# A change to a kernel

A Trainium2 kernel in raw Bass. Each change is traced through the code before it is run; then its result is given, and at the end why.

## The inputs

From the reference program:

~~~python
kernel_name = 'mk_lm_tower_d1_tok_ids512_r4_940e83'
~~~

The reference program's inputs, by name, type and shape:

~~~text
x: int32 [2, 2048]
L0_tok_embed_table: float32 [8000, 128]
L0_tok_conv_w: float32 [128, 3]
L0_tok_gamma: float32 [128]
L0_tok_beta: float32 [128]
L0_attn_ln1_w: float32 [128]
L0_attn_ln1_b: float32 [128]
L0_attn_in_proj_w: float32 [4, 512, 128]
L0_attn_conv_w: float32 [4, 256, 4]
L0_attn_conv_b: float32 [4, 256]
L0_attn_x_proj_w: float32 [4, 40, 256]
L0_attn_dt_proj_w: float32 [4, 256, 8]
L0_attn_dt_proj_b: float32 [4, 256]
L0_attn_A_log: float32 [4, 256, 16]
L0_attn_D_param: float32 [4, 256]
L0_attn_out_proj_w: float32 [4, 128, 256]
L0_attn_block_norm_w: float32 [4, 128]
L0_attn_norm_f_w: float32 [128]
L0_attn_ln2_w: float32 [128]
L0_attn_ln2_b: float32 [128]
L0_attn_fc1_w: float32 [512, 128]
L0_attn_fc1_b: float32 [512]
L0_attn_fc2_w: float32 [128, 512]
L0_attn_fc2_b: float32 [128]
L0_ffn_Wr: float32 [128, 8]
L0_ffn_br: float32 [8]
L0_ffn_W1: float32 [8, 128, 512]
L0_ffn_b1: float32 [8, 512]
L0_ffn_W2: float32 [8, 512, 128]
L0_ffn_b2: float32 [8, 128]
~~~

## The kernel

This version passes the check below. Parts that the changes do not touch are left out, as marked.

~~~python
from contextlib import ExitStack
import concourse.bass as bass
import numpy as np
from concourse import mybir
F32 = mybir.dt.float32
BF16 = mybir.dt.bfloat16
U32 = mybir.dt.uint32
ALU = mybir.AluOpType
ACT = mybir.ActivationFunctionType
AX = mybir.AxisListType.X
ds = bass.ds
P = 128
TC = 512
BATCH = 2
TOK = 4096
NCH = TOK // TC
CPB = NCH // BATCH
TT = TC // P
NL = 4
HV = 2
NS = 16
KC = 4
KT = 3
R = 8
DI = HV * P
UN = HV * NS
ITEMS = NL * NCH
E = 8
# ... lines 29 to 31 left out
SQRT_HALF = 0.5 ** 0.5
LOG_EXP = "natural_log_exp_and_others"
VEC = {}
_at = 0
for _name, _n in (("tok_w", KT), ("tok_gamma", 1), ("tok_beta", 1), ("ln1_w", 1), ("ln1_b", 1), ("norm_f", 1),
                  ("ln2_w", 1), ("ln2_b", 1), ("fc2_b", 1), ("block_norm", NL), ("fc1_b", HB),
                  ("conv_b", NL * HV), ("dt_b", NL * HV), ("D", NL * HV), ("b1", E * HB),
                  ("A", NL * HV * NS)):
    VEC[_name] = _at
    _at += _n
NVEC = _at
CON = {}
_at = 0
for _name, _n in (("ident", P), ("mean", P), ("center", P), ("pick", 2 * NS), ("keep", ITEMS), ("eps", 1), ("one", 1),
                  ("rank", E)):
    CON[_name] = _at
    _at += _n
# ... lines 49 to 59 stand in the diff
        one_round(k)
def later(k):
    return not isinstance(k, int) or k > 0
def lm_tower(nc, tok, embed, vec, con, win_x, win_z, conv_w, xproj, dtw, outw, fc1, fc2, wr, br, w1, w2, b2, out):
    ctx = ExitStack()
    with ctx:
        def sb(name, shape, dt=F32):
            return ctx.enter_context(nc.sbuf_tensor(name, shape, dt))
        def sem(name):
            return ctx.enter_context(nc.semaphore(name))
        psum = ctx.enter_context(nc.psum_tensor("banks", [P, 8, TC], F32))
        def bank(b):
            return psum[:, b, :]
        h0_d = nc.dram_tensor("h0_scratch", [NCH, P, TC], F32, kind="Internal").ap()
        s_d = nc.dram_tensor("s_scratch", [NCH, P, TC], F32, kind="Internal").ap()
        w_d = nc.dram_tensor("front_scratch", [NL, P, NW], F32, kind="Internal").ap()
        V = sb("V", [P, NVEC])
        Cn = sb("Cn", [P, NCON])
        r = sb("r", [P, NCH, TC])
        ident = Cn[:, CON["ident"]:CON["ident"] + P]
        meanw = Cn[:, CON["mean"]:CON["mean"] + P]
        center = Cn[:, CON["center"]:CON["center"] + P]
        eps = Cn[:, CON["eps"]:CON["eps"] + 1]
        one = Cn[:, CON["one"]:CON["one"] + 1]
        def v(name, k=0):
# ... lines 85 to 92 stand in the diff
        zs = sb("zs", [P, 2, HV, TC])
        stack = sb("stack", [96, 2, TC], BF16)
        pick = sb("pick", [96, 2 * NS, P], BF16)
        wf = sb("wf", [P, NW])
        wo = sb("wo", [P, HV, P])
        hn = sb("hn", [P, KC - 1 + TC])
        h_init = sb("h_init", [P, HV, NS])
        sq = sb("sq", [P, TC])
        lnv = sb("lnv", [P, TC])
        rstd = sb("rstd", [P, TC])
        xd = sb("xd", [P, TC])
        rest = sb("rest", [96, TC])
        mid = sb("mid", [96, TC], BF16)
        ea = sb("ea", [P, HV, TC])
        pos = sb("pos", [P, HV, TC])
        w1p = sb("w1p", [P, HV, TC])
        lg = sb("lg", [P, HV, TC])
        small = sb("small", [P, HV, TC])
        small_pos = sb("small_pos", [P, HV, TC])
        yt = sb("yt", [P, TC])
        yz = sb("yz", [P, HV, TC])
# ... lines 114 to 125 left out
        g_tok = h_ring[:, 0:4, :].rearrange("p (s t) c -> p s (t c)", s=2)[:, :, 0:TT * P]
        idx = sb("idx", [P, TOK // P], U32)
        emb = [h_ring[:, 4 + 2 * s:6 + 2 * s, :].rearrange("p a b -> p (a b)")[:, 0:KT - 1 + TC] for s in range(2)]
        ta = [h_ring[:, 8 + s, :] for s in range(2)]
        tb = [h_ring[:, 10 + s, :] for s in range(2)]
        s_sq = [h_ring[:, 12 + s, :] for s in range(2)]
        s_rs = [h_ring[:, 14 + s, :] for s in range(2)]
        s_ln = [decay[:, s, :] for s in range(2)]
        s_y = [decay[:, 2 + s, :] for s in range(2)]
        s_h0 = [prod[:, s, :] for s in range(2)]
        s_s = [prod[:, 2 + s, :] for s in range(2)]
        wx_all = c_all[:, :, :].rearrange("p a b -> p (a b)")[:, 0:NL * DI].rearrange("p (l d) -> p l d", l=NL)
        cw_all = c_all[:, :, :].rearrange("p a b -> p (a b)")[:, NL * DI:NL * DI * (1 + KC)]
        cw_all = cw_all.rearrange("p (l k d) -> p l k d", l=NL, k=KC)
        with nc.Block() as block:
            @block.sync
            def _(sp):
# ... lines 143 to 147 left out
                for l in range(NL):
                    sp.wait_ge(w_zero, l + 1)
                    sp.dma_start(wf[:, W_Z:W_Z + DI], win_z[:, l, :]).then_inc(w_out, 16)
                    for h in range(HV):
                        for rep in range(3):
                            sp.dma_start(wf[:, W_X + h * P + 32 * rep:W_X + h * P + 32 * rep + 32],
                                         xproj[l, :, h, R:R + 2 * NS]).then_inc(w_out, 16)
                        sp.dma_start(wf[:, W_X + h * P + 96:W_X + h * P + 96 + R], xproj[l, :, h, 0:R]).then_inc(w_out, 16)
                    sp.dma_start(wf[96:96 + R, W_DT:W_DT + DI], dtw[l, :, :]).then_inc(w_out, 16)
                    sp.wait_ge(w_out, (11 * l + 10) * 16)
                    sp.wait_ge(picked, l + 2)
                    sp.dma_start(w_d[l, :, :], wf[:, :]).then_inc(w_out, 16)
# ... lines 160 to 174 left out
            def _(pool):
                pool.memset(hn[:, :], 0.0)
# ... lines 177 to 189 left out
            def _(pe):
                pe.wait_ge(loaded, 32)
                def one_round(k):
                    for s in range(2):
                        pe.wait_ge(gathered[s], (k + 1) * 16 * TT)
                        for t in range(TT):
                            last = pe.transpose(bank(4 * s)[:, t * P:(t + 1) * P], g_tok[:, s, t * P:(t + 1) * P], ident)
                        last.then_inc(q0["turned"][s], 1)
                    for m, (src, ready, count) in enumerate(((ta, "tap2", k + 1), (s_h0, "h0_made", k + 1),
# ... lines 199 to 209 left out
            def _(act):
                act.preload_act_table_set(LOG_EXP)
                act.wait_ge(loaded, 32)
                a_all = V[:, VEC["A"]:VEC["A"] + NL * HV * NS]
                act.activation(a_all, a_all, ACT.Exp).then_inc(picked, 1)
                def one_round(k):
# ... lines 216 to 219 left out
                    for m in (1, 2, 3):
# ... lines 221 to 223 left out
                        for s in range(2):
# ... lines 225 to 227 left out
                            act.activation(s_rs[s], s_ln[s], ACT.Exp, scale=-0.5).then_inc(q0["rst"][s], 1)
# ... lines 229 to 242 left out
            def _(dve):
                dve.wait_ge(loaded, 32)
                pk = Cn[0:96, CON["pick"]:CON["pick"] + 2 * NS]
                dve.tensor_copy(pick[:, :, :], pk.unsqueeze(2).to_broadcast([96, 2 * NS, P]))
                dve.memset(wf[:, W_X:NW], 0.0).then_inc(w_zero, 1)
                dve.wait_ge(picked, 1)
                a_all = V[:, VEC["A"]:VEC["A"] + NL * HV * NS]
                dve.tensor_scalar(a_all, a_all, -1.0, None, ALU.mult)
                dve.wait_ge(folded, 32)
                for l in range(NL):
                    if l:
                        dve.wait_ge(neg_a, l)
                    src = wx_all[:, l, :].unsqueeze(1).to_broadcast([P, KC, DI])
                    dve.tensor_tensor(wf[:, 0:KC * DI].rearrange("p (k d) -> p k d", k=KC), src, cw_all[:, l, :, :],
                                      ALU.mult).then_inc(picked, 1)
# ... lines 258 to 263 left out
                def one_round(k):
# ... lines 265 to 269 left out
                    for s in range(2):
                        dve.wait_ge(q0["emb"][s], k + 1)
                        dve.wait_ge(q0["hist"][s], k + 1)
                        dve.tensor_scalar(ta[s], emb[s][:, 0:TC], v("tok_w", 0), None, ALU.mult)\
                           .then_inc(q0["tap0"][s], 1)
                        dve.wait_ge(q0["tap0"][s], k + 2)
                        dve.scalar_tensor_tensor(tb[s], emb[s][:, 1:1 + TC], v("tok_w", 1), ta[s], ALU.mult, ALU.add)\
                           .then_inc(q0["tap1"][s], 1)
                        dve.wait_ge(q0["tap1"][s], k + 1)
                        dve.scalar_tensor_tensor(ta[s], emb[s][:, 2:2 + TC], v("tok_w", 2), tb[s], ALU.mult, ALU.add)\
                           .then_inc(q0["tap2"][s], 1)
                    for m in (1, 2, 3):
                        for s in range(2):
# ... lines 283 to 286 left out
                            dve.tensor_tensor(s_s[s] if m == 2 else s_y[s], bank(4 * s + 1), s_rs[s], ALU.mult)\
# ... lines 288 to 297 left out
        xs_in = sem("xs_in")
# ... lines 299 to 312 left out
        bank_full = sem("bank_full")
        bank_free = sem("bank_free")
        b_full = sem("b_full")
        decay_in = sem("decay_in")
        c_in = sem("c_in")
        drive_in = sem("drive_in")
        scanned = sem("scanned")
        kept = sem("kept")
        prod_in = sem("prod_in")
        prod_used = sem("prod_used")
        yt_in = sem("yt_in")
        yz_in = sem("yz_in")
        o_full = sem("o_full")
        def col(t, k):
            return t[:, ds(k, 1)] if not isinstance(k, int) else t[:, k:k + 1]
        def par(t, i, h):
            return t[:, i % 2, h, :]
        def par2(t, i):
            return t[:, i % 2, :, :]
# ... lines 332 to 341 stand in the diff
                def load(j):
                    l = j // NCH
                    if not isinstance(j, int) or j > 0:
                        sp.wait_ge(bank_full, fill(j - 2, ("dt", 1)) + 1)
                    src = w_d[l, :, :]
                    sp.dma_start(wf[:, :], src).then_inc(front_in, 16)
                def load_out(j):
                    l = j // NCH
                    if not isinstance(j, int) or j > 0:
                        sp.wait_ge(o_full, j)
                    src = outw[l, :, :]
                    sp.dma_start(wo[:, :, :].rearrange("p h n -> p (h n)"), src).then_inc(out_in, 16)
                load(0)
                load_out(0)
                with sp.Fori(1, ITEMS) as j:
                    load(j)
                    load_out(j)
            @block.tensor
            def _(pe):
                def take(i, use):
                    f = fill(i, use)
                    if not isinstance(f, int) or f >= 2:
                        pe.wait_ge(bank_free, f - 1)
                def bring(i, u):
                    g = UN * i + u
                    h, n = (u % UN) // NS, u % NS
# ... lines 368 to 376 stand in the diff
                    take(i, use)
                    if n == 0:
                        pe.wait_ge(stack_in, j + 1)
                    pe.matmul(shared(i, use), pick[:, NS + n, :], par_s(j), start=True, stop=True)\
                      .then_inc(bank_full, 1)
                def add_up(i, u):
                    g, h, n = UN * i + u, u // NS, u % NS
                    if n == 0 and h == 0 and (not isinstance(i, int) or i > 0):
                        pe.wait_ge(yt_in, 2 * i - 1)
# ... lines 386 to 392 stand in the diff
                    for h in range(HV):
                        mm = pe.matmul(bank(Y[1]), wo[:, h, :], yz[:, h, :], start=(h == 0), stop=(h == HV - 1))
# ... lines 395 to 465 stand in the diff
            def _(act):
                def decays(i, u):
                    g, h, n = UN * i + u, (u % UN) // NS, u % NS
# ... lines 469 to 477 stand in the diff
                    if not isinstance(j, int) or j > 0:
                        act.wait_ge(prod_in, UN * (j - 1) + NS + n + 1)
                    act.activation(c_all[:, n, :], shared(i, use), ACT.Copy).then_inc(c_in, 1)
                    act.wait_ge(c_in, NS * j + n + 1)
                    act.sem_inc(bank_free, 1)
                def front(i, step):
                    j = i + 1
                    l = j // NCH
                    if step == "square":
                        act.wait_ge(r_ready, j + 1)
                        act.activation(sq[:, :], chunk(j), ACT.Square).then_inc(squared, 1)
                    elif step == "rstd":
                        act.wait_ge(bank_full, fill(i, ("stat", 0)) + 1)
                        act.activation(lnv[:, :], shared(i, ("stat", 0)), ACT.Ln, bias=eps).then_inc(bank_free, 1)
                        act.wait_ge(bank_free, fill(i, ("stat", 0)) + 1)
                        act.activation(rstd[:, :], lnv[:, :], ACT.Exp, scale=-0.5).then_inc(rstd_in, 1)
                    elif step in ("z0", "z1"):
                        h = int(step[1])
                        act.wait_ge(bank_full, fill(i, ("z", h)) + 1)
                        act.activation(ea[:, h, :], shared(i, ("z", h)), ACT.Copy).then_inc(bank_free, 1)
                    elif step == "silu":
                        if not isinstance(j, int) or j > 1:
                            act.wait_ge(yz_in, 2 * j - 2)
                        for h in range(HV):
                            act.wait_ge(bank_full, fill(i, ("x", h)) + 1)
                            act.activation(par(xs, j, h), shared(i, ("x", h)), ACT.Silu,
                                           bias=col(V, VEC["conv_b"] + l * HV + h)).then_inc(xs_in, 1)
                            act.wait_ge(xs_in, 2 * j + h + 1)
# ... lines 506 to 508 left out
                    elif step == "xd":
                        act.wait_ge(bank_full, fill(i, ("xd", 0)) + 1)
                        act.activation(xd[:, :], shared(i, ("xd", 0)), ACT.Copy).then_inc(xd_in, 1)
                        act.wait_ge(xd_in, j + 1)
                        act.sem_inc(bank_free, 1)
                    elif step in ("dt0", "dt1"):
                        h = int(step[2])
                        act.wait_ge(bank_full, fill(i, ("dt", h)) + 1)
                        if h == 0:
                            act.wait_ge(z_raw, j + 1)
                        dtb = col(V, VEC["dt_b"] + l * HV + h)
                        act.activation(ea[:, h, :], shared(i, ("dt", h)), ACT.Abs, bias=dtb).then_inc(abs_in, 1)
                        act.activation(pos[:, h, :], shared(i, ("dt", h)), ACT.Relu, bias=dtb).then_inc(bank_free, 1)
                    elif step == "exp":
                        act.wait_ge(abs_in, 2 * j + 2)
                        act.activation(ea[:, :, :], ea[:, :, :], ACT.Exp, scale=-1.0).then_inc(exp_in, 1)
                        act.wait_ge(exp_in, j + 1)
                        if not isinstance(j, int) or j > 0:
                            act.wait_ge(delta_in, j)
                        act.activation(small[:, :, :], ea[:, :, :], ACT.Square, scale=SQRT_HALF).then_inc(half_sq, 1)
# ... lines 529 to 555 stand in the diff
                body(ITEMS - 1, False, True)
            @block.vector
            def _(dve):
                def drive(i, u):
                    g, h = UN * i + u, (u % UN) // NS
# ... lines 561 to 570 stand in the diff
                    dve.wait_ge(drive_in, g + 1)
                    if not isinstance(g, int) or g >= NS:
# ... lines 573 to 579 stand in the diff
                    dve.wait_ge(scanned, UN * i + NS * (h + 1))
                    dve.tensor_scalar(h_init[:, h, :], h_ring[:, :, TC - 1:TC].rearrange("p n a -> p (n a)"),
                                      col(Cn, CON["keep"] + j), None, ALU.mult).then_inc(kept, 1)
                def gate(i, h):
                    dve.wait_ge(prod_used, UN * i + NS * (h + 1))
                    dve.scalar_tensor_tensor(yt[:, :], par(xs, i, h), col(V, VEC["D"] + (i // NCH) * HV + h),
                                             bank(Y[h]), ALU.mult, ALU.add).then_inc(yt_in, 1)
                    dve.wait_ge(yt_in, 2 * i + h + 1)
                    if h == 0 and (not isinstance(i, int) or i > 0):
                        dve.wait_ge(o_full, i)
                    dve.tensor_tensor(yz[:, h, :], yt[:, :], par(zs, i, h), ALU.mult).then_inc(yz_in, 1)
                def residual(i):
                    dve.wait_ge(o_full, i + 1)
                    dve.tensor_tensor(chunk(i), chunk(i), bank(Y[1]), ALU.add).then_inc(r_ready, 1)
                def front(i, step):
                    j = i + 1
                    l = j // NCH
                    if step == "hn":
                        if not isinstance(j, int) or j > 0:
                            dve.wait_ge(bank_full, fill(i - 1, ("x", 1)) + 1)
                        dve.tensor_scalar(hn[:, 0:KC - 1], hn[:, TC:TC + KC - 1], col(Cn, CON["keep"] + j), None,
                                          ALU.mult).then_inc(hist_in, 1)
                        dve.wait_ge(hist_in, j + 1)
                        dve.wait_ge(rstd_in, j + 1)
                        dve.scalar_tensor_tensor(hn[:, KC - 1:KC - 1 + TC], chunk(j), col(V, VEC["block_norm"] + l),
                                                 rstd[:, :], ALU.mult, ALU.mult).then_inc(hn_in, 1)
                    elif step == "hi":
                        dve.wait_ge(xd_in, j + 1)
                        dve.tensor_copy(par_s(j, 0, 96), xd[0:96, :]).then_inc(part_in, 1)
                    elif step == "rest":
                        dve.wait_ge(part_in, 3 * j + 1)
                        dve.tensor_tensor(rest[:, :], xd[0:96, :], par_s(j, 0, 96), ALU.subtract).then_inc(part_in, 1)
                    elif step == "mid":
                        dve.wait_ge(part_in, 3 * j + 2)
                        dve.tensor_copy(mid[:, :], rest[:, :]).then_inc(part_in, 1)
                    elif step == "lo":
                        dve.wait_ge(part_in, 3 * j + 3)
                        dve.tensor_copy(par_s(j, 32, 64), mid[32:64, :])
                        dve.tensor_tensor(par_s(j, 64, 96), rest[64:96, :], mid[64:96, :], ALU.subtract)\
                           .then_inc(stack_in, 1)
                    elif step == "plus":
                        dve.wait_ge(exp_in, j + 1)
                        dve.tensor_scalar(w1p[:, :, :], ea[:, :, :], 1.0, None, ALU.add).then_inc(plus_in, 1)
                    elif step == "err":
                        dve.wait_ge(ln_in, j + 1)
                        dve.scalar_tensor_tensor(w1p[:, :, :], w1p[:, :, :], -1.0, ea[:, :, :], ALU.add, ALU.subtract)\
                           .then_inc(err_in, 1)
                    elif step == "diff":
                        dve.wait_ge(base_in, j + 1)
                        dve.tensor_tensor(lg[:, :, :], lg[:, :, :], w1p[:, :, :], ALU.subtract).then_inc(soft, 1)
                    elif step == "choose":
                        dve.wait_ge(soft, 2 * j + 1)
                        dve.scalar_tensor_tensor(lg[:, :, :], ea[:, :, :], SMALL, lg[:, :, :], ALU.is_ge, ALU.mult)\
                           .then_inc(soft, 1)
                    elif step == "delta":
                        dve.wait_ge(soft, 2 * j + 2)
                        dve.tensor_tensor(par2(delta, j), lg[:, :, :], small_pos[:, :, :], ALU.add).then_inc(delta_in, 1)
                    elif step == "du":
                        dve.wait_ge(delta_in, j + 1)
# ... lines 639 to 646 stand in the diff
                            drive(i, u + 1)
                        if u == 0 and not first:
                            keep(i - 1, 1)
                        if u == NS and not last:
                            keep(i, 0)
                        scan(i, u, not last)
                        if u == 5 and not first:
# ... lines 654 to 660 stand in the diff
                                front(i, step)
                for slot in sorted(FRONT):
                    for step in FRONT[slot]:
                        front(-1, step)
                drive(0, 0)
                body(0, True, False)
                with dve.Fori(1, ITEMS - 1) as i:
                    body(i, False, False)
                body(ITEMS - 1, False, True)
                gate(ITEMS - 1, 1)
                residual(ITEMS - 1)
            @block.gpsimd
            def _(pool):
                def weigh(i, u):
                    g, h, n = UN * i + u, u // NS, u % NS
# ... lines 676 to 684 stand in the diff
                        pool.wait_ge(half_sq, j + 1)
                        pool.tensor_tensor(small[:, :, :], ea[:, :, :], small[:, :, :], ALU.subtract)\
                            .then_inc(small_in, 1)
                    elif step == "small_pos":
                        pool.wait_ge(small_in, j + 1)
                        pool.tensor_tensor(small_pos[:, :, :], small[:, :, :], pos[:, :, :], ALU.add)
# ... lines 691 to 697 stand in the diff
                        if not last:
                            for step in FRONT.get(u, []):
                                front(i, step)
                for slot in sorted(FRONT):
                    for step in FRONT[slot]:
                        front(-1, step)
                body(0, False)
                with pool.Fori(1, ITEMS - 1) as i:
                    body(i, False)
                body(ITEMS - 1, True)
        tail(nc, ctx, sem, bank, v, V, Cn, r, ident, meanw, center, eps, h0_d, s_d, fc1, fc2, wr, br, w1, w2, b2, out,
             h_ring, c_all, decay, prod, delta, du, xs, zs, sb)
def tail(nc, ctx, sem, bank, v, V, Cn, r, ident, meanw, center, eps, h0_d, s_d, fc1, fc2, wr, br, w1, w2, b2, out,
         h_ring, c_all, decay, prod, delta, du, xs, zs, sb):
    names = ["s_in", "h0_in", "sqd", "var", "rst", "logd", "cen", "scl", "hid", "hsum", "mlp1", "g_in", "mlp2", "a1", "h1",
             "xn", "out_kept", "rt", "lgt", "mx", "eq", "rk", "rm", "oh", "oht", "ohs", "b2f", "acc0", "th1",
# ... lines 714 to 716 left out
    flat = c_all[:, :, :].rearrange("p a b -> p (a b)")
    w1_s = flat[:, 0:E * HB * P].rearrange("p (e n) -> p e n", e=E)
    w2_s = flat[:, E * HB * P:2 * E * HB * P].rearrange("p (e k o) -> p e k o", e=E, k=HB)
    fc1_s = decay[:, 0, :]
    fc2_s = decay[:, 1, :].rearrange("p (k o) -> p k o", k=HB)
    wr_s = decay[:, 2, 0:E]
    br_s = decay[:, 2, E:2 * E]
    b2_s = decay[0:E, 3, 0:P]
    D = [delta[:, s, :, :] for s in range(2)]
    s_in = [D[s][:, 0, :] for s in range(2)]
    h0_in = [D[s][:, 1, :] for s in range(2)]
    sqb = [du[:, s, 0, :] for s in range(2)]
    lnb = [du[:, s, 1, :] for s in range(2)]
    rsb = [xs[:, s, 0, :] for s in range(2)]
    tmp = [xs[:, s, 1, :] for s in range(2)]
    hsum = [zs[:, s, 0, :] for s in range(2)]
    xn = [zs[:, s, 1, :] for s in range(2)]
    gel = [h_ring[:, 4 * s:4 * s + 4, :] for s in range(2)]
    hid = [h_ring[:, 8 + 4 * s:12 + 4 * s, :] for s in range(2)]
    h1 = [prod[:, s, :] for s in range(2)]
    acc = [prod[:, 2 + s, :] for s in range(2)]
    route = sb("route", [P, 2, 6, TT, E])
    top = sb("top", [P, 2, 2, TT])
    oht = sb("oht", [E, 2, TC])
# ... lines 741 to 749 left out
    with nc.Block() as block:
# ... lines 751 to 775 left out
        def _(pe):
            pe.wait_ge(w_loaded, 7 * 16)
            def one_round(k):
# ... lines 779 to 795 left out
                for s in range(2):
                    for b in range(HB):
                        pe.wait_ge(q["g_in"][s], HB * k + b + 1)
                        mm = pe.matmul(bank(4 * s + 2), fc2_s[:, b, :], gel[s][:, b, :], start=(b == 0),
                                       stop=(b == HB - 1))
                    mm.then_inc(q["mlp2"][s], 1)
# ... lines 802 to 805 left out
                for s in range(2):
                    pe.wait_ge(q["scl"][s], 2 * k + 2)
                    for t in range(TT):
                        mm = pe.matmul(bank(4 * s)[:, t * E:(t + 1) * E], xn[s][:, t * P:(t + 1) * P], wr_s,
                                       start=True, stop=True)
                    mm.then_inc(q["rt"][s], 1)
                for s in range(2):
                    pe.wait_ge(q["oh"][s], k + 1)
                    for t in range(TT):
                        mm = pe.transpose(bank(4 * s + 1)[0:E, t * P:(t + 1) * P], oh[s][:, t, :], ident)
                    mm.then_inc(q["oht"][s], 1)
                for s in range(2):
                    pe.wait_ge(q["ohs"][s], k + 1)
                    for t in range(TT):
                        mm = pe.matmul(bank(4 * s + 2)[:, t * P:(t + 1) * P], oht[:, s, t * P:(t + 1) * P], b2_s,
                                       start=True, stop=True)
                    mm.then_inc(q["b2f"][s], 1)
                for s in range(2):
                    pe.wait_ge(q["ohs"][s], k + 1)
                    for t in range(TT):
                        mm = pe.transpose(bank(4 * s + 1)[:, t * P:(t + 1) * P], h1[s][:, t * P:(t + 1) * P], ident)
                    mm.then_inc(q["th1"][s], 1)
# ... lines 828 to 833 left out
                def down(s, e):
# ... lines 835 to 839 left out
                    for t in range(TT):
                        for b in range(HB):
                            mm = pe.matmul(bank(4 * s + 2)[:, t * P:(t + 1) * P], hid[s][:, b, t * P:(t + 1) * P],
                                           w2_s[:, e, b, :], start=(b == 0), stop=(b == HB - 1))
                    mm.then_inc(q["dn"][s], 1)
# ... lines 845 to 856 left out
        def _(act):
            def one_round(k):
                act.preload_act_table_set(LOG_EXP)
                def rs(m, s):
# ... lines 861 to 863 left out
                    act.activation(rsb[s], lnb[s], ACT.Exp, scale=-0.5).then_inc(q["rst"][s], 1)
                def square(m, s):
# ... lines 866 to 873 left out
                for s in range(2):
                    square(1, s)
# ... lines 876 to 887 left out
                for s in range(2):
                    square(2, s)
# ... lines 890 to 905 left out
        def _(dve):
            dve.wait_ge(w_loaded, 7 * 16)
            def one_round(k):
# ... lines 909 to 911 left out
                def hidden(s):
                    dve.wait_ge(q["rst"][s], 3 * k + 1)
                    dve.scalar_tensor_tensor(tmp[s], chunk(k, s), v("norm_f"), rsb[s], ALU.mult, ALU.mult)\
# ... lines 915 to 919 left out
                def scaled(m, dst):
                    def f(s):
                        dve.wait_ge(q["rst"][s], 3 * k + m + 1)
                        dve.tensor_tensor(dst[s], bank(4 * s + 1), rsb[s], ALU.mult).then_inc(q["scl"][s], 1)
# ... lines 924 to 938 left out
                for s in range(2):
# ... lines 940 to 948 left out
                    dve.tensor_tensor(rk[s], eq[s], rank, ALU.mult).then_inc(q["rk"][s], 1)
# ... lines 950 to 959 left out
                for e in range(E):
                    for s in range(2):
                        dve.wait_ge(q["dn"][s], E * k + e + 1)
                        dve.tensor_tensor(tmp[s].rearrange("p (t c) -> p t c", t=TT),
                                          bank(4 * s + 2).rearrange("p (t c) -> p t c", t=TT),
                                          oh[s][:, :, e:e + 1].to_broadcast([P, TT, P]), ALU.mult)\
# ... lines 966 to 973 left out
def kernel(**inputs):
# ... lines 975 to 980 left out
    vec = np.concatenate([
# ... lines 982 to 985 left out
        a[pre + "A_log"].reshape(NL, HV, P, NS).transpose(2, 0, 1, 3).reshape(P, NL * HV * NS)], axis=1)
    con = np.zeros((P, NCON), np.float32)
    con[:, CON["ident"]:CON["ident"] + P] = np.eye(P)
    con[:, CON["mean"]:CON["mean"] + P] = 1.0 / P
    con[:, CON["center"]:CON["center"] + P] = np.eye(P) - 1.0 / P
    con[:, CON["pick"]:CON["pick"] + 2 * NS] = np.arange(P)[:, None] % (2 * NS) == np.arange(2 * NS)[None, :]
    con[:, CON["keep"]:CON["keep"] + ITEMS] = np.arange(ITEMS)[None, :] % CPB != 0
# ... lines 993 to 996 left out
    arrays = {
# ... lines 998 to 1001 left out
        "win_x": win[:, :, 0:DI],
        "win_z": win[:, :, DI:2 * DI],
        "conv_w": a[pre + "conv_w"].transpose(0, 2, 1),
        "xproj": a[pre + "x_proj_w"].reshape(NL, R + 2 * NS, HV, P).transpose(0, 3, 2, 1),
        "dtw": a[pre + "dt_proj_w"].transpose(0, 2, 1),
        "outw": a[pre + "out_proj_w"].reshape(NL, P, HV, P).transpose(0, 3, 2, 1).reshape(NL, P, HV * P),
# ... lines 1008 to 1022 left out
~~~

## The check

Each version is built for the chip and then run in the instruction-level simulator with its race detector on. The run must end, and the outputs must be finite and agree with the reference within bounds. A version can fail by a data race, a semaphore race, a deadlock, NaN or inf, wrong values, a read of memory that it has not written, or a refusal by the build. The simulator fills memory that was never written with NaN and refuses most reads of bytes that still belong to an earlier tile. The race detector takes semaphore waits and drains, with what follows from them, as order. Queue order serves between TensorE's matmuls and transposes, except in the row-tile case below; on another engine it does not order a compute instruction's write after an earlier compute instruction's read, whatever the distance. It also counts as data races, when nothing orders them, two engines on one PSUM bank and 32-partition quadrant, reads included; two matmuls from different row tiles of one tiling mode into one bank and quadrant; and two Pool instructions in which different Q7 cores both read or both write the same 16 partitions, the cores being counted from each operand's start partition. A wait on an engine's compute instruction covers its earlier compute instructions. Most reads of SBUF or PSUM bytes last written under another tensor's name are refused, padding included.

## Change 1, to the kernel above

~~~diff
--- before.py
+++ after.py
@@ -49,11 +49,18 @@
 NCON = _at
 W_TAP, W_Z, W_X, W_DT = 0, KC * DI, KC * DI + DI, KC * DI + 2 * DI
 NW = W_DT + DI
-BANK_USES = ([("C", n) for n in range(12, NS)]
-             + [("stat", 0), ("z", 0), ("z", 1), ("x", 0), ("x", 1), ("xd", 0), ("dt", 0), ("dt", 1)]
-             + [("C", n) for n in range(12)])
+ND, NP = 4, 8
+NB = 4
+LEAD_B, LEAD_A, LAG = 3, 3, 4
+FILLS = {0: [("C", 8)], 1: [("C", 9), ("stat", 0)], 2: [("C", 10)], 3: [("C", 11)], 4: [("C", 12), ("C", 13)],
+         5: [("C", 14), ("z", 0)], 6: [("C", 15), ("z", 1)], 10: [("x", 0)], 14: [("x", 1)], 17: [("xd", 0)],
+         19: [("dt", 0)], 20: [("dt", 1)]}
+FILLS.update({24 + n: [("C", n)] for n in range(8)})
+BANK_USES = [use for slot in sorted(FILLS) for use in FILLS[slot]]
 BANK_AT = {use: k for k, use in enumerate(BANK_USES)}
 NBU = len(BANK_USES)
+FIRST_USES = [use for use in BANK_USES if use[0] != "C" or use[1] < 8]
+FIRST_AT = {use: k for k, use in enumerate(FIRST_USES)}
 def rounds(eng, one_round):
     one_round(0)
     with eng.Fori(1, CPB) as k:
@@ -85,8 +92,8 @@
             return V[:, VEC[name] + k:VEC[name] + k + 1]
         h_ring = sb("h_ring", [P, NS, TC])
         c_all = sb("c_all", [P, NS, TC])
-        decay = sb("decay", [P, 4, TC])
-        prod = sb("prod", [P, 4, TC])
+        decay = sb("decay", [P, ND, TC])
+        prod = sb("prod", [P, NP, TC])
         delta = sb("delta", [P, 2, HV, TC])
         du = sb("du", [P, 2, HV, TC])
         xs = sb("xs", [P, 2, HV, TC])
@@ -332,10 +339,13 @@
         def chunk(i):
             return r[:, i % NCH, :]
         def fill(i, use):
-            return NBU * i + (NBU - 4) + BANK_AT[use]
+            if isinstance(i, int) and i < 0:
+                return FIRST_AT[use]
+            return NBU * i + len(FIRST_USES) + BANK_AT[use]
         def shared(i, use):
-            return bank(6 + BANK_AT[use] % 2)
-        Y, BB, DR = (0, 1), (2, 3), (4, 5)
+            first = isinstance(i, int) and i < 0
+            return bank(6 + (FIRST_AT[use] if first else BANK_AT[use]) % 2)
+        Y, BB = (0, 1), (2, 3, 4, 5)
         with nc.Block() as block:
             @block.sync
             def _(sp):
@@ -368,9 +378,9 @@
                     ii = i + u // UN
                     if u % UN == 0:
                         pe.wait_ge(stack_in, ii + 1)
-                    if not isinstance(g, int) or g >= 2:
-                        pe.wait_ge(drive_in, g - 1)
-                    pe.matmul(bank(BB[u % 2]), pick[:, n, :], par_s(ii), start=True, stop=True).then_inc(b_full, 1)
+                    if not isinstance(g, int) or g >= NB:
+                        pe.wait_ge(scanned, g - NB + 1)
+                    pe.matmul(bank(BB[u % NB]), pick[:, n, :], par_s(ii), start=True, stop=True).then_inc(b_full, 1)
                 def par_s(i):
                     return stack[:, i % 2, :]
                 def bring_c(i, j, n, use):
@@ -386,7 +396,7 @@
                     if n == 0 and h == 1 and (not isinstance(i, int) or i > 0):
                         pe.wait_ge(r_ready, NCH + i)
                     pe.wait_ge(prod_in, g + 1)
-                    pe.matmul(bank(Y[h]), ident, prod[:, u % 4, :], start=(n == 0), stop=(n == NS - 1)).then_inc(prod_used, 1)
+                    pe.matmul(bank(Y[h]), ident, prod[:, u % NP, :], start=(n == 0), stop=(n == NS - 1)).then_inc(prod_used, 1)
                 def project(i):
                     pe.wait_ge(yz_in, 2 * i + 2)
                     pe.wait_ge(out_in, 16 * (i + 1))
@@ -395,71 +405,73 @@
                     mm.then_inc(o_full, 1)
                 def front(i, step):
                     j = i + 1
-                    if step == "stat":
+                    what, h = step[0], step[1]
+                    if what == "stat":
                         take(i, ("stat", 0))
                         pe.wait_ge(squared, j + 1)
                         pe.matmul(shared(i, ("stat", 0)), meanw, sq[:, :], start=True, stop=True).then_inc(bank_full, 1)
-                    elif step[0] == "z":
-                        h = int(step[1])
+                    elif what == "z":
                         take(i, ("z", h))
                         if h == 0:
                             pe.wait_ge(hn_in, j + 1)
                             pe.wait_ge(front_in, 16 * (j + 1))
                         pe.matmul(shared(i, ("z", h)), wf[:, W_Z + h * P:W_Z + h * P + P], hn[:, KC - 1:KC - 1 + TC],
                                   start=True, stop=True).then_inc(bank_full, 1)
-                    elif step in ("x0", "x1"):
-                        h = int(step[1])
-                        take(i, ("x", h))
-                        for k in range(KC):
-                            o = W_TAP + k * DI + h * P
-                            mm = pe.matmul(shared(i, ("x", h)), wf[:, o:o + P], hn[:, k:k + TC],
-                                           start=(k == 0), stop=(k == KC - 1))
-                        mm.then_inc(bank_full, 1)
-                    elif step == "xd":
-                        take(i, ("xd", 0))
-                        pe.wait_ge(xs_in, 2 * j + 2)
-                        for h in range(HV):
-                            mm = pe.matmul(shared(i, ("xd", 0)), wf[:, W_X + h * P:W_X + h * P + P], par(xs, j, h),
-                                           start=(h == 0), stop=(h == HV - 1))
-                        mm.then_inc(bank_full, 1)
-                    elif step in ("dt0", "dt1"):
-                        h = int(step[2])
+                    elif what == "x":
+                        k = step[2]
+                        if k == 0:
+                            take(i, ("x", h))
+                        o = W_TAP + k * DI + h * P
+                        mm = pe.matmul(shared(i, ("x", h)), wf[:, o:o + P], hn[:, k:k + TC],
+                                       start=(k == 0), stop=(k == KC - 1))
+                        if k == KC - 1:
+                            mm.then_inc(bank_full, 1)
+                    elif what == "xd":
+                        if h == 0:
+                            take(i, ("xd", 0))
+                            pe.wait_ge(xs_in, 2 * j + 2)
+                        mm = pe.matmul(shared(i, ("xd", 0)), wf[:, W_X + h * P:W_X + h * P + P], par(xs, j, h),
+                                       start=(h == 0), stop=(h == HV - 1))
+                        if h == HV - 1:
+                            mm.then_inc(bank_full, 1)
+                    elif what == "dt":
                         take(i, ("dt", h))
                         if h == 0:
                             pe.wait_ge(xd_in, j + 1)
                         pe.matmul(shared(i, ("dt", h)), wf[:, W_DT + h * P:W_DT + h * P + P], xd[:, :],
                                   start=True, stop=True).then_inc(bank_full, 1)
-                FRONT = {4: ["stat"], 7: ["z0"], 8: ["z1"], 9: ["x0"], 11: ["x1"], 14: ["xd"], 16: ["dt0"], 17: ["dt1"]}
+                FRONT = {1: [("stat", 0)], 5: [("z", 0)], 6: [("z", 1)], 16: [("xd", 0)], 17: [("xd", 1)],
+                         19: [("dt", 0)], 20: [("dt", 1)]}
+                FRONT.update({7 + 4 * h + k: [("x", h, k)] for h in range(HV) for k in range(KC)})
                 def body(i, first, last):
                     for u in range(UN):
-                        w = u - 3
+                        w = u - LAG
                         if w >= 0:
                             add_up(i, w)
                         elif not first:
                             add_up(i - 1, w + UN)
-                        if u + 2 < UN or not last:
-                            bring(i, u + 2)
-                        if u < 4:
-                            bring_c(i, i, 12 + u, ("C", 12 + u))
+                        if u + LEAD_B < UN or not last:
+                            bring(i, u + LEAD_B)
+                        for use in FILLS.get(u, []):
+                            if use[0] == "C" and (use[1] >= 8 or not last):
+                                bring_c(i, i if use[1] >= 8 else i + 1, use[1], use)
                         if u == 7 and not first:
                             project(i - 1)
                         if not last:
                             for step in FRONT.get(u, []):
                                 front(i, step)
-                            if 20 <= u:
-                                bring_c(i, i + 1, u - 20, ("C", u - 20))
                 for slot in sorted(FRONT):
                     for step in FRONT[slot]:
                         front(-1, step)
-                for n in range(12):
+                for n in range(8):
                     bring_c(-1, 0, n, ("C", n))
-                bring(0, 0)
-                bring(0, 1)
+                for u in range(LEAD_B):
+                    bring(0, u)
                 body(0, True, False)
                 with pe.Fori(1, ITEMS - 1) as i:
                     body(i, False, False)
                 body(ITEMS - 1, False, True)
-                for u in range(UN - 3, UN):
+                for u in range(UN - LAG, UN):
                     add_up(ITEMS - 1, u)
                 project(ITEMS - 1)
             @block.scalar
@@ -469,9 +481,9 @@
                     ii = i + u // UN
                     if u % UN == 0:
                         act.wait_ge(delta_in, ii + 1)
-                    if not isinstance(g, int) or g >= 4:
-                        act.wait_ge(scanned, g - 3)
-                    act.activation(decay[:, u % 4, :], par(delta, ii, h), ACT.Exp,
+                    if not isinstance(g, int) or g >= ND:
+                        act.wait_ge(scanned, g - ND + 1)
+                    act.activation(decay[:, u % ND, :], par(delta, ii, h), ACT.Exp,
                                    scale=col(V, VEC["A"] + (ii // NCH) * UN + h * NS + n)).then_inc(decay_in, 1)
                 def copy_c(i, j, n, use):
                     act.wait_ge(bank_full, fill(i, use) + 1)
@@ -529,27 +541,33 @@
                     elif step == "ln":
                         act.wait_ge(plus_in, j + 1)
                         act.activation(lg[:, :, :], w1p[:, :, :], ACT.Ln).then_inc(ln_in, 1)
-                FRONT = {2: ["square"], 5: ["rstd"], 8: ["z0"], 9: ["z1"], 12: ["silu"], 15: ["xd"], 17: ["dt0"],
-                         18: ["dt1"], 19: ["exp"], 21: ["ln"]}
+                FRONT = {0: ["square"], 2: ["rstd"], 6: ["z0"], 7: ["z1"], 15: ["silu"], 18: ["xd"], 20: ["dt0"],
+                         21: ["dt1"], 22: ["exp"], 24: ["ln"]}
                 def body(i, first, last):
                     for u in range(UN):
-                        if u + 2 < UN or not last:
-                            decays(i, u + 2)
-                        if u < 4:
-                            copy_c(i, i, 12 + u, ("C", 12 + u))
+                        if u + LEAD_A < UN or not last:
+                            decays(i, u + LEAD_A)
+                        if u == 0 and not first:
+                            copy_c(i - 1, i, 7, ("C", 7))
+                        for use in FILLS.get(u - 1, []):
+                            if use[0] == "C" and (use[1] >= 8 or not last):
+                                copy_c(i, i if use[1] >= 8 else i + 1, use[1], use)
+                            elif use == ("stat", 0) and not last:
+                                front(i, "rstd")
+                            elif use[0] == "z" and not last:
+                                front(i, "z%d" % use[1])
                         if not last:
                             for step in FRONT.get(u, []):
-                                front(i, step)
-                            if 20 <= u:
-                                copy_c(i, i + 1, u - 20, ("C", u - 20))
+                                if step not in ("rstd", "z0", "z1"):
+                                    front(i, step)
                 act.preload_act_table_set(LOG_EXP)
                 for slot in sorted(FRONT):
                     for step in FRONT[slot]:
                         front(-1, step)
-                for n in range(12):
+                for n in range(8):
                     copy_c(-1, 0, n, ("C", n))
-                decays(0, 0)
-                decays(0, 1)
+                for u in range(LEAD_A):
+                    decays(0, u)
                 body(0, True, False)
                 with act.Fori(1, ITEMS - 1) as i:
                     body(i, False, False)
@@ -561,10 +579,8 @@
                     ii = i + u // UN
                     if u % UN == 0:
                         dve.wait_ge(du_in, ii + 1)
-                    if not isinstance(g, int) or g >= 2:
-                        dve.wait_ge(scanned, g - 1)
                     dve.wait_ge(b_full, g + 1)
-                    dve.tensor_tensor(bank(DR[u % 2]), par(du, ii, h), bank(BB[u % 2]), ALU.mult).then_inc(drive_in, 1)
+                    dve.tensor_tensor(bank(BB[u % NB]), par(du, ii, h), bank(BB[u % NB]), ALU.mult).then_inc(drive_in, 1)
                 def scan(i, u, keeps):
                     g, h, n = UN * i + u, u // NS, u % NS
                     dve.wait_ge(decay_in, g + 1)
@@ -573,7 +589,7 @@
                         dve.wait_ge(prod_in, g - NS + 1)
                     if n == 0 and (not isinstance(g, int) or g > 0):
                         dve.wait_ge(kept, 2 * i + h if h == 0 or keeps else 2 * i)
-                    dve.tensor_tensor_scan(h_ring[:, n, :], decay[:, u % 4, :], bank(DR[u % 2]),
+                    dve.tensor_tensor_scan(h_ring[:, n, :], decay[:, u % ND, :], bank(BB[u % NB]),
                                            h_init[:, h, n:n + 1], ALU.mult, ALU.add).then_inc(scanned, 1)
                 def keep(i, h):
                     j = i + 1
@@ -639,8 +655,8 @@
                         dve.tensor_tensor(par2(du, j), par2(delta, j), par2(xs, j), ALU.mult).then_inc(du_in, 1)
                 def par_s(i, a, b):
                     return stack[a:b, i % 2, :]
-                FRONT = {6: ["hn"], 15: ["hi"], 16: ["rest"], 17: ["mid"], 18: ["lo"], 20: ["plus"], 22: ["err"],
-                         24: ["diff"], 25: ["choose"], 26: ["delta"], 27: ["du"]}
+                FRONT = {4: ["hn"], 18: ["hi"], 19: ["rest"], 20: ["mid"], 21: ["lo"], 23: ["plus"], 24: ["err"],
+                         26: ["diff"], 27: ["choose"], 28: ["delta"], 29: ["du"]}
                 def body(i, first, last):
                     for u in range(UN):
                         if u + 1 < UN or not last:
@@ -654,7 +670,7 @@
                             gate(i - 1, 1)
                         if u == 9 and not first:
                             residual(i - 1)
-                        if u == 20:
+                        if u == 22:
                             gate(i, 0)
                         if not last:
                             for step in FRONT.get(u, []):
@@ -676,9 +692,9 @@
                     if h == 0:
                         pool.wait_ge(c_in, NS * i + n + 1)
                     pool.wait_ge(scanned, g + 1)
-                    if not isinstance(g, int) or g >= 4:
-                        pool.wait_ge(prod_used, g - 3)
-                    pool.tensor_tensor(prod[:, u % 4, :], h_ring[:, n, :], c_all[:, n, :], ALU.mult).then_inc(prod_in, 1)
+                    if not isinstance(g, int) or g >= NP:
+                        pool.wait_ge(prod_used, g - NP + 1)
+                    pool.tensor_tensor(prod[:, u % NP, :], h_ring[:, n, :], c_all[:, n, :], ALU.mult).then_inc(prod_in, 1)
                 def front(i, step):
                     j = i + 1
                     if step == "small":
@@ -691,7 +707,7 @@
                     elif step == "base":
                         pool.wait_ge(err_in, j + 1)
                         pool.tensor_tensor(w1p[:, :, :], w1p[:, :, :], small[:, :, :], ALU.add).then_inc(base_in, 1)
-                FRONT = {19: ["small"], 20: ["small_pos"], 22: ["base"]}
+                FRONT = {22: ["small"], 23: ["small_pos"], 24: ["base"]}
                 def body(i, last):
                     for u in range(UN):
                         weigh(i, u)
~~~

### Trace

1. The diff, hunk by hunk.
   - Constants: ND=4, NP=8, NB=4, leads and LAG. FILLS gives each use of PSUM banks 6 and 7 a slot. BANK_USES follows from FILLS, and FIRST_USES/FIRST_AT number the prologue.
   - Tensors: `prod` grows from 4 to 8 slots.
   - `fill`/`shared`: new numbering for semaphores `bank_full`/`bank_free`. BB becomes banks 2 to 5 and DR goes.
   - PE: `bring` waits on `scanned`, `add_up` uses `prod[u % NP]`, the x and xd matmuls are spread over slots, and C fills move per FILLS.
   - ACT: decays lead by 3, and copies run one slot after their fill.
   - DVE: `drive` works in place in BB, `scan` reads BB, and slots move.
   - Pool: `prod` slots and front slots change.

2. Is there SBUF room for 8192 more bytes?
   - Main tensors: r 16384, h_ring and c_all 65536, decay 8192, prod 16384, delta/du/xs/zs 32768, stack 2048, pick 8192, wf 7168, wo 1024, hn 2060, h_init 128. Subtotal 159884.
   - Then sq/lnv/rstd/xd 8192, rest 2048, mid 1024, six 4096-byte tiles 24576, yt 2048, yz 4096. Subtotal 201868.
   - V is 812 if HB is 4, Cn 1832, idx 128, and the tail's route, top and oht 5696. Total 210336.
   - The Trainium skill gives about 208 KiB usable, so about 2,500 remain. Lines 114 to 125 and 741 to 749 are left out; the printed tensors fit.

3. Numbering.
   - BANK_AT: C8 0, C9 1, stat 2, C10 3, C11 4, C12 5, C13 6, C14 7, z0 8, C15 9, z1 10, x0 11, x1 12, xd 13, dt0 14, dt1 15, C0 to C7 16 to 23. NBU is 24.
   - FIRST_USES has 16 entries: stat 0 through dt1 7, then C0 to C7 at 8 to 15. Both counts are even, so bank parity follows the fill number.
   - Does `fill(j - 2, ("dt", 1))` with a loop register j=1 differ from the integer case? It gives 24·(-1)+16+15 = 7, and FIRST_AT for dt1 is 7. They agree.

4. PE fill order in a middle body. Slot 1 does C9 then stat, slot 5 C14 then z0, slot 6 C15 then z1. x0 opens at 7 and increments at 10, x1 runs 11 to 14, xd 16 to 17, dt 19 and 20, C0 to C7 24 to 31. No other use of banks 6 and 7 falls inside an open group, so order equals BANK_AT. ACT consumes in that same order: C8 at 1, C9 and rstd at 2, C10 at 3, and so on, with C7 by `copy_c(i - 1, i, 7, ("C", 7))` in the next body. Middle bodies are consistent.

5. Banks 2 to 5. `bring` for g waits `scanned` ≥ g-3, so scan g-4 has finished with that bank. `drive` waits `b_full` ≥ g+1 and writes in place over the same elements with one PSUM tensor input, while `par(du, ...)` is SBUF. `scan` waits `drive_in` ≥ g+1. PE is never in a bank DVE is still using; the `scanned` wait orders them.

6. `prod` with 8 slots: Pool waits `prod_used` ≥ g-7, and PE waits `prod_in` ≥ g+1. UN=32 is a multiple of 8, so slots carry over between items.

7. Do the moved front steps deadlock in a middle body?
   - ACT silu at 15 needs x1 from PE slot 14, and PE xd at 16 needs silu.
   - DVE plus at 23 needs exp at ACT 22, ACT ln at 24 needs plus, DVE err at 24 needs ln, and Pool base at 24 needs err.
   - DVE diff at 26 needs base, and ACT decays at slot 29 need delta from DVE slot 28.
   - `gate(i, 0)` at 22 needs `prod_used` 32i+16, which PE gives at slot 19.
   - Each wait points to work at or before it in time; no cycle appears.

8. What does the last body do, where `last` is True and i=31? The PE loop fills only `use[0] == "C" and (use[1] >= 8 or not last)`, and `if not last:` removes every `front(i, step)`, stat included. The numbering does not change: `return NBU * i + len(FIRST_USES) + BANK_AT[use]`. The base is 24·31+16 = 760: C8 is 760, C9 761, C10 763, C11 764. Number 762 belonged to stat, which is never issued. Before the change the four C uses came first in BANK_USES, so nothing was skipped ahead of them.

9. Counting it out. After body 30 and the copy of C7, `bank_full` and `bank_free` are both 760.
   - PE slot 0, C8: the `take` wait is `bank_free` ≥ 759. Passes; `bank_full` = 761.
   - PE slot 1, C9: wait ≥ 760. Passes; `bank_full` = 762.
   - ACT slot 1 copies C8 on `bank_full` ≥ 761, and slot 2 copies C9 on ≥ 762. `bank_free` = 762.
   - PE slot 2, C10: `pe.wait_ge(bank_free, f - 1)` is ≥ 762. Passes; `bank_full` = 763.
   - ACT slot 3, C10: `act.wait_ge(bank_full, fill(i, use) + 1)` is ≥ 764. The count is 763, so ACT stops.
   - PE slot 3, C11: wait `bank_free` ≥ 763. The count is 762, so PE stops.

10. Can anything else raise either count? In the last body `bank_full` is raised only by `bring_c` and the PE front. `bank_free` comes only from `copy_c` (`act.sem_inc(bank_free, 1)`) and ACT's front, whose `rstd` branch is guarded by `not last`. No line makes up the missing stat. PE's wait for 763 needs ACT's copy of C10, and ACT's wait for 764 needs PE's C11: a closed cycle on any schedule. ACT then issues no further decays, DVE and Pool starve, and the tail is never reached.

11. Remaining places.
   - `stack` for item i+1 is written at DVE 18 to 21. Its parity was last read for item i-1, whose C15 came at slot 6 of body i-1, long covered by the xd chain.
   - xs for i+1 is guarded by `act.wait_ge(yz_in, 2 * j - 2)`, which `gate(i - 1, 1)` at slot 5 satisfies.
   - sq, ea and hn keep their waits.

12. Weighing. The SBUF sum is tight but the printed lines fit, and neither a race nor a wrong bank was found in the first 31 items. The skipped stat fill in the last item leaves `bank_full` one short of its number, which stops PE and ACT on every schedule. The forecast is a deadlock in item 31, at C10 and C11.

Verdict before the run: it deadlocks (chance of passing: 3 in 100).

### Result

The version deadlocked.

~~~text
DeadlockException: Deadlock detected!
simulate(): machine quiescent with 15 timeline(s) still parked — deadlock:
  Core 0: SP waits for PE, PE waits for SP.
  The program has branches, so an instruction said to be still to come may never run.
  Core 0: SP is stuck at I-5916 (FusedRegOps, just before kernel.py:363): o_full (Sem175) is 0 and must be >= 1. PE I-1027 (Matmult, kernel.py:404) would add 1, but comes 14 instructions after I-997, where PE is stuck; 2 more instructions would add to it.
  Core 0: PE is stuck at I-997 (Matmult, kernel.py:418): front_in (Sem140) is 32 and must be >= 48. SP I-648 (DMACopy, kernel.py:357) adds 16 on each pass of its loop, and SP is stuck in that loop at I-5916.
  Core 0: PL is stuck at I-3568 (EventSemaphore, just before kernel.py:697): scanned (Sem169) is 40 and must be >= 41. DVE I-2696 (TensorScalarPtr, kernel.py:592) adds 1 on each pass of its loop, and DVE is stuck in that loop at I-2835; 63 more instructions would add to it.
  Core 0: ACT is stuck at I-1875 (Activation, kernel.py:509): bank_full (Sem163) is 48 and must be >= 49. PE I-917 (Matmult, kernel.py:390) adds 1 on
~~~

## Trying a fix

PE holds `front_in` at 32, needing 48; SP holds `o_full` at 0, needing 1. With j = 2, 48 is 16·(j+1), the wait of z0 in body 1, and needs `load(2)`. SP issues that after `load_out(1)`, whose `o_full` ≥ 1 comes from `project(0)` at slot 7 of body 1. The change moved z0 from slot 7, behind `project`, to slot 5. ACT's 49 is z0's fill 48 plus one; its line is cut there. A repair must issue `load(j + 1)` before `load_out(j)`; `wf` is guarded by its own `bank_full` wait, so slots can stay. Trace steps 8 to 10 hold for item 31: C10 waits for 764 at 763. Its eight C uses need consecutive numbers and matching banks, in both `fill` and `shared`.

~~~diff
--- before.py
+++ after.py
@@ -62,4 +62,6 @@
 FIRST_USES = [use for use in BANK_USES if use[0] != "C" or use[1] < 8]
 FIRST_AT = {use: k for k, use in enumerate(FIRST_USES)}
+LAST_USES = [use for use in BANK_USES if use[0] == "C" and use[1] >= 8]
+LAST_AT = {use: k for k, use in enumerate(LAST_USES)}
 def rounds(eng, one_round):
     one_round(0)
@@ -342,8 +344,11 @@
             if isinstance(i, int) and i < 0:
                 return FIRST_AT[use]
-            return NBU * i + len(FIRST_USES) + BANK_AT[use]
+            return NBU * i + len(FIRST_USES) + place(i, use)
+        def place(i, use):
+            if not isinstance(i, int):
+                return BANK_AT[use]
+            return (FIRST_AT if i < 0 else LAST_AT if i == ITEMS - 1 else BANK_AT)[use]
         def shared(i, use):
-            first = isinstance(i, int) and i < 0
-            return bank(6 + (FIRST_AT[use] if first else BANK_AT[use]) % 2)
+            return bank(6 + place(i, use) % 2)
         Y, BB = (0, 1), (2, 3, 4, 5)
         with nc.Block() as block:
@@ -364,7 +369,9 @@
                 load(0)
                 load_out(0)
-                with sp.Fori(1, ITEMS) as j:
-                    load(j)
+                load(1)
+                with sp.Fori(1, ITEMS - 1) as j:
+                    load(j + 1)
                     load_out(j)
+                load_out(ITEMS - 1)
             @block.tensor
             def _(pe):
~~~

`load(j + 1)` now depends only on dt1 of body j - 1, before z0 of body j; its loop ends at item 31, and `load_out(31)` follows. In the last body C8 to C15 become 760 to 767, so C10 waits for 763, the count PE gives, and banks 6 and 7 still alternate. No tensor grows. The remaining risks are a race in the reordered slots that the early stop hid, and the left-out lines. Chance of passing: 85 in 100.

The patched version passed the check.

The run confirms the patch as a whole; no hunk was tested alone, and it was not run on a chip. It cures the fault and gives up nothing of the change. "A repair must issue `load(j + 1)`" is too strong: z0 back behind `project` also breaks the cycle. "depends only on dt1 of body j - 1" is false: `load(j + 1)` also queues behind `load_out(j - 1)`, whose wait `project(j - 2)` meets earlier.

## Why change 1 failed

The rule comes from the code: each queue stops at an unmet wait, and everything behind it in that queue waits too. The first kernel had the same SP loop. There z0 stood in slot 7, and `project(i - 1)` precedes the `front` calls of that slot, which protected it. The Trainium skill's page on debugging hangs names unsatisfiable semaphore waits as a cause, so a chip would hang too.

The trace in hindsight. The outcome was reached by a wrong cause. Steps 8 to 10 decided it, with the skipped stat fill in item 31; the run stopped in body 1 and never got there.
Step 7 is false: "Each wait points to work at or before it in time; no cycle appears". PE's slot 5 wait for the weights rests, through SP's queue, on work of slot 7.
Step 12 is false: "The forecast is a deadlock in item 31, at C10 and C11"; it is in body 1, at z0.
The item 31 fault follows from the code (760, 763 and 764 recount correctly), but no run reached it unrepaired. The patched version does not have it: `LAST_AT` numbers C8 to C15 as 0 to 7 in the last body.
Step 2 rests partly on left-out lines.
Step 11 names the wrong last reader of `stack`. The B matmuls of `bring(i, u + LEAD_B)` read item i-1's half up to slot 28 of body i-1, well after C15; the xd chain of body i follows them on PE, so the conclusion holds.

To carry over. When a step that waits on a DMA moves earlier in an engine's schedule, trace the issuing queue: list every wait ahead of that DMA there, and check that none needs work the moved step now precedes.
